# A change to a kernel

A Trainium2 kernel in Tile for eight cores. Each change is traced through the code before it is run; then its result is given, and at the end why.

## The inputs

From the reference program:

~~~python
kernel_name = 'mk_adj_resnorm_d4_adj_256_89f9fb'
~~~

The reference program's inputs, by name, type and shape, before any split over the cores:

~~~text
x: bfloat16 [16, 1024, 256]
adj: bfloat16 [16, 1024, 1024]
L0_gnn_W_q: bfloat16 [256, 256]
L0_gnn_W_k: bfloat16 [256, 256]
L0_gnn_W_v: bfloat16 [256, 256]
L0_gnn_W_e: bfloat16 [8, 1]
L0_gnn_W_o: bfloat16 [256, 256]
L1_gnn_gamma: bfloat16 [256]
L1_gnn_beta: bfloat16 [256]
L1_gnn_W_self: bfloat16 [256, 256]
L1_gnn_W_neigh: bfloat16 [256, 256]
L2_gnn_W_rel: bfloat16 [256, 256]
L2_gnn_b_rel: bfloat16 [256]
L2_gnn_W_root: bfloat16 [256, 256]
L2_gnn_ln_gamma: bfloat16 [256]
L2_gnn_ln_beta: bfloat16 [256]
L3_gnn_eps: bfloat16 [1]
L3_gnn_W1: bfloat16 [256, 512]
L3_gnn_b1: bfloat16 [512]
L3_gnn_W2: bfloat16 [512, 256]
L3_gnn_b2: bfloat16 [256]
~~~

## The kernel

This version passes the check below. Lines that stand in the diff are not repeated here, as marked.

~~~python
from collections import deque
from contextlib import ExitStack
import concourse.bass as bass
from concourse import mybir
from concourse.masks import make_identity
BF = mybir.dt.bfloat16
F32 = mybir.dt.float32
I32 = mybir.dt.int32
ACT = mybir.ActivationFunctionType
ALU = mybir.AluOpType
PSUM = bass.MemoryType.PSUM
BIG = 1e30
# ... lines 13 to 19 stand in the diff
def kernel(tc, ins, outs):
    with ExitStack() as es:
        _body(tc, tc.nc, ins, outs, es)
def _body(tc, nc, ins, outs, es):
    nc.scalar.preload_act_table_set("natural_log_exp_and_others")
    const = es.enter_context(tc.tile_pool(name="const", bufs=1))
    sb = es.enter_context(tc.tile_pool(name="sb", bufs=2))
    small = es.enter_context(tc.tile_pool(name="small", bufs=4))
    ps_ = es.enter_context(tc.tile_pool(name="ps", bufs=1, space=PSUM))
    def bank(shape, dt, tag="mm"):
        return ps_.tile(shape, dt, name=tag, tag=tag, bufs={"sc": 5, "mm": 2, "acc": 1}[tag])
    xnat = [const.tile([128, T, D], BF, name=f"x0_{b}") for b in range(NB)]
    nat = {}
    def load_x(b):
        nc.sync.dma_start(out=xnat[b][:], in_=ins["x"][b].rearrange("(p t) f -> p t f", t=T))
    def load_adj(b, c):
        nat[b, c] = sb.tile([128, 2, 1024], BF, name="nat", tag="nat", bufs=3)
        nc.sync.dma_start(out=nat[b, c][:], in_=ins["adj"][b].rearrange("(p t) j -> p t j", t=T)[:, 2 * c : 2 * c + 2, :])
    def load_w(name, kt, cols, eng, temp=False):
        w = sb.tile([128, kt, cols], BF, name="P", tag="P", bufs=8) if temp else const.tile([128, kt, cols], BF, name="w_" + name)
        eng.dma_start(out=w[:], in_=ins[name].rearrange("(k p) o -> p k o", p=128))
        return w
    load_x(0)
    we_b = const.tile([128, H], BF, name="we_b")
    nc.scalar.dma_start(out=we_b[:], in_=ins["L0_gnn_W_e"].rearrange("h o -> (o h)").partition_broadcast(128))
    wk, wq = (load_w("L0_gnn_W_" + c, 2, D, nc.scalar, True) for c in "kq")
    load_adj(0, 0)
    wv = load_w("L0_gnn_W_v", 2, D, nc.scalar, True)
    load_adj(0, 1)
    wo = load_w("L0_gnn_W_o", 2, D, nc.sync, True)
    load_adj(0, 2)
    warm = sb.tile([128, 512], BF, name="P", tag="P", bufs=8)
    nc.gpsimd.memset(warm[:], 0.0)
    ident = const.tile([128, 128], BF, name="ident")
    make_identity(nc, ident[:])
    pow2 = const.tile([128, H], F32, name="pow2")
    for h in range(H):
        nc.gpsimd.memset(pow2[:, h : h + 1], float(1 << h))
    eps_t = const.tile([128, 1], F32, name="eps_t")
    nc.gpsimd.memset(eps_t[:], EPS)
    vx = [const.tile([128, T, H, HD + 1], BF, name=f"vx{b}") for b in range(NB)]
    for b in range(NB):
        nc.gpsimd.memset(vx[b][:, :, :, HD : HD + 1], 1.0)
    wef = const.tile([128, H], F32, name="wef")
    neg = const.tile([128, H], F32, name="neg")
    sgn = const.tile([128, H], F32, name="sgn")
    mask = const.tile([128, 1], F32, name="mask")
    maski = const.tile([128, 1], I32, name="maski")
    diag = const.tile([128, H, 128], BF, name="diag")
    def edge_weights():
        nc.vector.tensor_copy(out=wef[:], in_=we_b[:])
        nc.vector.tensor_scalar(out=neg[:], in0=wef[:], scalar1=0.0, scalar2=None, op0=ALU.is_lt)
        nc.vector.tensor_scalar(out=sgn[:], in0=neg[:], scalar1=-2.0, scalar2=1.0, op0=ALU.mult, op1=ALU.add)
        nc.vector.tensor_tensor(out=neg[:], in0=neg[:], in1=pow2[:], op=ALU.mult)
        nc.vector.reduce_sum(out=mask[:], in_=neg[:], axis=mybir.AxisListType.X)
        nc.vector.tensor_copy(out=maski[:], in_=mask[:])
        nc.vector.tensor_tensor(out=wef[:], in0=wef[:], in1=sgn[:], op=ALU.mult)
        nc.vector.tensor_scalar(out=wef[:], in0=wef[:], scalar1=1e-20, scalar2=None, op0=ALU.max)
        nc.vector.tensor_tensor(out=wef[:], in0=wef[:], in1=sgn[:], op=ALU.mult)
        for h in range(H):
            nc.vector.tensor_scalar(out=diag[:, h, :], in0=ident[:], scalar1=wef[:, h : h + 1], scalar2=None, op0=ALU.mult)
    def signs(eng, heads):
        v = eng.value_load(maski[0:1, 0:1], min_val=0, max_val=255)
        return {h: eng.snap((v >> h) & 1, min_val=0, max_val=1) for h in heads}
    wT = {}
    def w_transpose(nm, w, eng, tag="sc"):
        ps = bank([128, 2, D], BF, tag)
        for kt in range(2):
            for ot in range(2):
                nc.tensor.transpose(ps[:, kt, ot * 128 : (ot + 1) * 128], w[:, ot, kt * 128 : (kt + 1) * 128], ident[:])
        wT[nm] = const.tile([128, 2, D], BF, name=f"wT{nm}")
        eng(out=wT[nm][:], in_=ps[:])
    adjT = [const.tile([128, T, 1024], BF, name=f"adjT{b}") for b in range(NB)]
    qT = [const.tile([128, 2, 1024], BF, name=f"qT{b}") for b in range(NB)]
    kT = [const.tile([128, 2, 1024], BF, name=f"kT{b}") for b in range(NB)]
    s_in = [const.tile([128, T], F32, name=f"s_in{b}") for b in range(NB)]
    s_out = [const.tile([128, T], F32, name=f"s_out{b}") for b in range(NB)]
    apn = {}
    for b in range(NB):
        nc.gpsimd.memset(s_out[b][:], 0.0)
    xT = [None] * NB
    def cp(e, out, in_):
        (nc.scalar.copy if e == "A" else nc.vector.tensor_copy)(out=out, in_=in_)
    def x_transpose(b, tag, e):
        xT[b] = sb.tile([128, 2, 1024], BF, name="xT", tag="xT", bufs=1)
        for f in range(2):
            ps = bank([128, 1024], BF, tag)
            for t in range(T):
                nc.tensor.transpose(ps[:, t * 128 : (t + 1) * 128], xnat[b][:, t, f * 128 : (f + 1) * 128], ident[:])
            cp(e[f], xT[b][:, f, :], ps[:])
    def proj(b, nm, hg, ih, tag, e):
        dst = (qT if nm == "q" else kT)[b]
        ps = bank([128, 512], F32, tag)
        sl = slice(ih * 512, (ih + 1) * 512)
        for k in range(2):
            nc.tensor.matmul(ps[:], wT[nm][:, k, hg * 128 : (hg + 1) * 128], xT[b][:, k, sl], start=(k == 0), stop=(k == 1))
        if nm == "k":
            cp(e, dst[:, hg, sl], ps[:])
        elif e == "A":
            nc.scalar.mul(out=dst[:, hg, sl], in_=ps[:], mul=HD**-0.5)
        else:
            nc.vector.tensor_scalar(out=dst[:, hg, sl], in0=ps[:], scalar1=HD**-0.5, scalar2=None, op0=ALU.mult)
    def vproj(b, j2, tag, e):
        ps = bank([128, 2, D], F32, tag)
        for u in range(2):
            for k in range(2):
                jt = j2 * 2 + u
                nc.tensor.matmul(ps[:, u, :], xT[b][:, k, jt * 128 : (jt + 1) * 128], wT["v"][:, k, :], start=(k == 0), stop=(k == 1))
        cp(e, vx[b][:, j2 * 2 : j2 * 2 + 2, :, 0:HD], ps[:].rearrange("p u (h d) -> p u h d", d=HD))
    def adj_T(b, c, u, tag, e):
        ps = bank([128, T, 128], BF, tag)
        for tj in range(T):
            nc.tensor.transpose(ps[:, tj, :], nat[b, c][:, u, bass.DynSlice(tj, 128, T)], ident[:])
        t = 2 * c + u
        cp(e, adjT[b][:, :, t * 128 : (t + 1) * 128], ps[:])
    def adj_mask(b, c, u, pool_an):
        if u == 0:
            apn[b, c] = sb.tile([128, 2, T, IB], BF, name="apn", tag="apn", bufs=2)
        src = adjT[b][:, :, (2 * c + u) * 128 : (2 * c + u + 1) * 128]
        us = slice(u * 128, (u + 1) * 128)
        m = sb.tile([128, T, 128], BF, name="msk", tag="msk", bufs=2)
        nc.vector.tensor_scalar(out=m[:], in0=src, scalar1=0.0, scalar2=-BIG, op0=ALU.is_equal, op1=ALU.mult)
        nc.vector.tensor_tensor(out=apn[b, c][:, 0, :, us], in0=src, in1=m[:], op=ALU.add)
        (nc.gpsimd if pool_an else nc.vector).tensor_tensor(out=apn[b, c][:, 1, :, us], in0=src, in1=m[:], op=ALU.subtract)
    def pool_sum(dst, src, n, length):
        t = sb.tile([128, 1024], F32, name="tree", tag="tree", bufs=1)
        v = t[:, 0 : n * length // 2].rearrange("p (n l) -> p n l", n=n)
        half = length // 2
        nc.gpsimd.tensor_tensor(out=v, in0=src[:, :, 0:half], in1=src[:, :, half:length], op=ALU.add)
        while half > 2:
            half //= 2
# ... lines 151 to 169 stand in the diff
    def attention(b):
        pend = deque()
        def av(n):
            while len(pend) > n:
                ib, hg, jp, r, p, acc = pend.popleft()
                for u in range(2):
                    for it in range(2):
                        first = jp == 0 and u == 0 and r == 0 and it == 0
                        last = jp == 3 and u == 1 and r == 3 and it == 1
                        if first:
                            acc.append(bank([128, 2, 4, HD + 1], F32, "acc"))
                        nc.tensor.matmul(acc[0][:, it, r, :], p[:, u, it * 128 : (it + 1) * 128], vx[b][:, jp * 2 + u, hg * 4 + r, :],
                                         start=first, stop=last, skip_group_check=True)
                if jp == 3 and r == 3:
                    w = rs[b][:, ib, hg, :, :]
                    nc.vector.reciprocal(out=w, in_=acc[0][:, :, :, HD])
                    nc.vector.tensor_tensor(out=att[b, ib][:, :, hg * 128 : (hg + 1) * 128].rearrange("p t (h d) -> p t h d", d=HD),
                                            in0=acc[0][:, :, :, 0:HD], in1=w.unsqueeze(3).to_broadcast([128, 2, 4, HD]), op=ALU.mult)
        for ib in range(4):
            isl = slice(ib * IB, (ib + 1) * IB)
            att[b, ib] = sb.tile([128, 2, D], BF, name="att", tag="att", bufs=3)
            for hg in range(2):
                acc = []
                for jp in range(4):
                    j0 = jp * 2
                    lag = len(pend)
                    sc = [None] * 4
                    def bias(r, sel):
                        return apn[b, ib][:, bass.ds(sel[hg * 4 + r], 1), j0 : j0 + 2, :].rearrange("p o j i -> p (o j) i")
                    for r in range(4):
                        sc[r] = bank([128, 2, IB], F32, "sc")
                        if r not in DVE_HEADS[b]:
                            nc.tensor.matmul(sc[r][:], diag[:, hg * 4 + r, :], bias(r, sel_pe), start=True, stop=False, skip_group_check=True)
                        if r < 3:
                            lag -= 1
                            av(max(lag, 2))
                    for u in range(2):
                        for r in range(4):
                            nc.tensor.matmul(sc[r][:, u, :], kT[b][32 * r : 32 * r + 32, hg, (j0 + u) * 128 : (j0 + u + 1) * 128],
                                             qT[b][32 * r : 32 * r + 32, hg, isl], start=(u == 0 and r in DVE_HEADS[b]), stop=(u == 1),
                                             tile_position=(32 * r, 0), skip_group_check=True)
                    av(2)
                    for r in range(4):
                        h = hg * 4 + r
                        if r in DVE_HEADS[b]:
                            nc.vector.scalar_tensor_tensor(out=sc[r][:], in0=bias(r, sel_dve), scalar=wef[:, h : h + 1], in1=sc[r][:], op0=ALU.mult, op1=ALU.add)
                    for r in range(4):
                        p = sb.tile([128, 2, IB], BF, name="P", tag="P", bufs=8)
                        nc.scalar.activation(out=p[:], in_=sc[r][:], func=ACT.Exp)
                        pend.append((ib, hg, jp, r, p, acc))
# ... lines 220 to 268 stand in the diff
            for u in range(2):
# ... lines 270 to 362 stand in the diff
            isl = slice(ih * 512, (ih + 1) * 512)
            ps = bank([128, 512], F32)
            for k in range(2):
                nc.tensor.matmul(ps[:], W["w1"][:, k, m * 128 : (m + 1) * 128], h3[:, k, isl], start=(k == 0), stop=(k == 1))
            if m % 2 == 0:
                nc.scalar.activation(out=hid[ih][:, m, :], in_=ps[:], func=ACT.Relu, bias=W["b1"][:, m : m + 1])
# ... lines 369 to 443 stand in the diff
        W["wn"], W["ws"] = load_w("L1_gnn_W_neigh", 2, D, nc.gpsimd), load_w("L1_gnn_W_self", 2, D, nc.gpsimd)
        def load_vec(name, kt):
            v = const.tile([128, kt], BF, name="v_" + name)
            nc.gpsimd.dma_start(out=v[:], in_=ins[name].rearrange("(k p) -> p k", p=128))
            vf = const.tile([128, kt], F32, name="vf_" + name)
            nc.gpsimd.tensor_copy(out=vf[:], in_=v[:])
            return vf
        W["g1"], W["be1"] = load_vec("L1_gnn_gamma", 2), load_vec("L1_gnn_beta", 2)
        W["wsum"] = const.tile([128, 2, D], BF, name="wsum")
        nc.gpsimd.tensor_tensor(out=W["wsum"][:], in0=W["ws"][:], in1=W["wn"][:], op=ALU.add)
        W["wrel"], W["wroot"] = load_w("L2_gnn_W_rel", 2, D, nc.gpsimd), load_w("L2_gnn_W_root", 2, D, nc.gpsimd)
# ... lines 455 to 465 stand in the diff
        nc.gpsimd.dma_start(out=epsb[:], in_=ins["L3_gnn_eps"][:].partition_broadcast(128))
        eps1 = const.tile([128, 1], F32, name="eps1")
# ... lines 468 to 539 stand in the diff
~~~

## The check

Each version is built for the chip and then run in the instruction-level simulator with its race detector on. The run must end, and the outputs must be finite and agree with the reference within bounds. A version can fail by a data race, a semaphore race, a deadlock, NaN or inf, wrong values, a read of memory that it has not written, or a refusal by the build. The simulator fills memory that was never written with NaN and refuses most reads of bytes that still belong to an earlier tile. Tile gives a tile its slot at its first write; tiles of one tag take their slots in the order in which the code first writes them, while other ready work may be reordered; a deadlock over slots is found when the kernel is built.

## Change 1, to the kernel above

~~~diff
--- before.py
+++ after.py
@@ -13,7 +13,7 @@
 EPS = 1e-5
 NB, T, D, H, HD = 2, 8, 256, 8, 32
 IB = 256
-DVE_HEADS = ((), (3,))
+DVE_HEADS = ((3,), (2, 3))
 def input_shard_spec():
     ax = ("core_a", "core_b", "hbm")
     return {"x": (ax, None, None), "adj": (ax, None, None)}
@@ -151,19 +151,18 @@
             nc.gpsimd.tensor_tensor(out=v[:, :, 0:half], in0=v[:, :, 0:half], in1=v[:, :, half : 2 * half], op=ALU.add)
         nc.gpsimd.tensor_tensor(out=dst, in0=v[:, :, 0], in1=v[:, :, 1], op=ALU.add)
     def degrees(b, c):
-        z2 = small.tile([128, 2], F32, name="dg2", tag="dg2")
-        pool_sum(z2[:], nat[b, c][:], 2, 1024)
-        inv_sqrt(s_in[b][:, 2 * c : 2 * c + 2], z2[:], 1.0, 2)
+        pool_sum(s_in[b][:, 2 * c : 2 * c + 2], nat[b, c][:], 2, 1024)
         z = small.tile([128, T], F32, name="dg", tag="dg")
         pool_sum(z[:], adjT[b][:, :, c * 256 : (c + 1) * 256], T, 256)
         nc.gpsimd.tensor_tensor(out=s_out[b][:], in0=z[:], in1=s_out[b][:], op=ALU.add)
-    def inv_sqrt(dst, src, sg, n):
+    def inv_sqrt(dst, sg, n):
         z = small.tile([128, n], F32, name="z", tag=f"z{n}")
-        nc.vector.tensor_scalar(out=z[:], in0=src, scalar1=0.0, scalar2=None, op0=ALU.is_equal)
-        nc.vector.tensor_tensor(out=dst, in0=src, in1=z[:], op=ALU.add)
+        nc.vector.tensor_scalar(out=z[:], in0=dst, scalar1=0.0, scalar2=None, op0=ALU.is_equal)
+        nc.vector.tensor_tensor(out=dst, in0=dst, in1=z[:], op=ALU.add)
+        nc.vector.tensor_scalar(out=z[:], in0=z[:], scalar1=-sg, scalar2=sg, op0=ALU.mult, op1=ALU.add)
         nc.scalar.activation(out=dst, in_=dst, func=ACT.Ln)
         nc.scalar.activation(out=dst, in_=dst, func=ACT.Exp, scale=-0.5)
-        nc.vector.tensor_scalar(out=z[:], in0=z[:], scalar1=-sg, scalar2=sg, op0=ALU.mult, op1=ALU.add)
+        yield
         nc.vector.tensor_tensor(out=dst, in0=dst, in1=z[:], op=ALU.mult)
     att = {}
     rs = [const.tile([128, 4, 2, 2, 4], F32, name=f"rs{b}") for b in range(NB)]
@@ -220,49 +219,64 @@
                     yield
         av(0)
         yield
-    def ln(y, xo, xh=None, act=False):
+    def ln(y, xo, xh=None):
+        n = 2 if xh is None else 4
         st = small.tile([128, 2, 6], F32, name="st", tag="st")
         mv = small.tile([128, 2, 2], F32, name="mv", tag="mv")
-        rstd = small.tile([128, 2], F32, name="rstd", tag="rstd")
+        ve = small.tile([128, 4], F32, name="ve", tag="ve")
         nmr = small.tile([128, 2], F32, name="nmr", tag="nmr")
         for u in range(2):
             nc.vector.bn_stats(out=st[:, u, :], in_=y[:, u, :])
             nc.vector.bn_aggr(out=mv[:, u, :], in_=st[:, u, :])
-        nc.scalar.activation(out=rstd[:], in_=mv[:, :, 1], func=ACT.Ln, bias=eps_t[:])
-        nc.scalar.activation(out=rstd[:], in_=rstd[:], func=ACT.Exp, scale=-0.5)
-        nc.vector.scalar_tensor_tensor(out=nmr[:], in0=mv[:, :, 0], scalar=-1.0, in1=rstd[:], op0=ALU.mult, op1=ALU.mult)
-        for u in range(2):
-            if act:
-                nc.scalar.activation(out=xo[:, u, :], in_=y[:, u, :], func=ACT.Identity, scale=rstd[:, u : u + 1], bias=nmr[:, u : u + 1])
-            else:
-                nc.vector.tensor_scalar(out=xo[:, u, :], in0=y[:, u, :], scalar1=rstd[:, u : u + 1], scalar2=nmr[:, u : u + 1], op0=ALU.mult, op1=ALU.add)
+        nc.vector.tensor_scalar(out=ve[:, 0:2], in0=mv[:, :, 1], scalar1=EPS, scalar2=None, op0=ALU.add)
         if xh is not None:
-            r2 = small.tile([128, 2], F32, name="r2", tag="r2")
-            nc.vector.tensor_tensor(out=r2[:], in0=rstd[:], in1=rstd[:], op=ALU.mult)
-            nc.vector.tensor_tensor(out=r2[:], in0=r2[:], in1=mv[:, :, 1], op=ALU.mult)
-            nc.scalar.activation(out=r2[:], in_=r2[:], func=ACT.Ln, bias=eps_t[:])
-            nc.scalar.activation(out=r2[:], in_=r2[:], func=ACT.Exp, scale=-0.5)
+            nc.vector.reciprocal(out=ve[:, 2:4], in_=ve[:, 0:2])
+            nc.vector.tensor_tensor(out=ve[:, 2:4], in0=ve[:, 2:4], in1=mv[:, :, 1], op=ALU.mult)
+            nc.vector.tensor_scalar(out=ve[:, 2:4], in0=ve[:, 2:4], scalar1=EPS, scalar2=None, op0=ALU.add)
+        nc.scalar.activation(out=ve[:, 0:n], in_=ve[:, 0:n], func=ACT.Ln)
+        nc.scalar.activation(out=ve[:, 0:n], in_=ve[:, 0:n], func=ACT.Exp, scale=-0.5)
+        yield
+        nc.vector.scalar_tensor_tensor(out=nmr[:], in0=mv[:, :, 0], scalar=-1.0, in1=ve[:, 0:2], op0=ALU.mult, op1=ALU.mult)
+        for u in range(2):
+            nc.vector.tensor_scalar(out=xo[:, u, :], in0=y[:, u, :], scalar1=ve[:, u : u + 1], scalar2=nmr[:, u : u + 1], op0=ALU.mult, op1=ALU.add)
+        if xh is not None:
             for u in range(2):
-                nc.vector.tensor_scalar(out=xh[:, u, :], in0=xo[:, u, :], scalar1=r2[:, u : u + 1], scalar2=None, op0=ALU.mult)
+                nc.vector.tensor_scalar(out=xh[:, u, :], in0=xo[:, u, :], scalar1=ve[:, 2 + u : 3 + u], scalar2=None, op0=ALU.mult)
     class Lazy(dict):
         def __init__(self, tag, shape, bufs):
             self.tag, self.shape, self.bufs = tag, shape, bufs
         def __missing__(self, b):
             self[b] = sb.tile(self.shape, BF, name=self.tag, tag=self.tag, bufs=self.bufs)
             return self[b]
-    x1 = x2 = x3 = xo4 = Lazy("xs", [128, T, D], 2)
-    hT = [Lazy("hT", [128, 2, 1024], 2)] * 2
+    xs = Lazy("xs", [128, T, D], 2)
+    hT = Lazy("hT", [128, 2, 1024], 2)
     us = [Lazy("us", [128, T, D], 3) for _ in range(2)]
     W = {}
+    done = set()
+    chains = []
+    def start(ch):
+        next(ch)
+        chains.append(ch)
     def tsl(c):
         return slice(2 * c, 2 * c + 2)
-    def to_T(b, l, c, src, g, be):
+    def new(tag, dt, bufs):
+        return sb.tile([128, 2, D], dt, name=tag, tag=tag, bufs=bufs)
+    def to_T(b, c, src, g, be, e):
         ps = bank([128, 2, 256], BF)
         for f in range(2):
             for u in range(2):
                 nc.tensor.transpose(ps[:, f, u * 128 : (u + 1) * 128], src[:, u, f * 128 : (f + 1) * 128], ident[:])
         for f in range(2):
-            nc.vector.tensor_scalar(out=hT[l][b][:, f, c * 256 : (c + 1) * 256], in0=ps[:, f, :], scalar1=g[:, f : f + 1], scalar2=be[:, f : f + 1], op0=ALU.mult, op1=ALU.add)
+            dst = hT[b][:, f, c * 256 : (c + 1) * 256]
+            if e == "A":
+                nc.scalar.activation(out=dst, in_=ps[:, f, :], func=ACT.Identity, scale=g[:, f : f + 1], bias=be[:, f : f + 1])
+            else:
+                nc.vector.tensor_scalar(out=dst, in0=ps[:, f, :], scalar1=g[:, f : f + 1], scalar2=be[:, f : f + 1], op0=ALU.mult, op1=ALU.add)
+    def weight_mm(ps, b, c, w, start=True, stop=True):
+        for u in range(2):
+            t = 2 * c + u
+            for k in range(2):
+                nc.tensor.matmul(ps[:, u, :], hT[b][:, k, t * 128 : (t + 1) * 128], w[:, k, :], start=start and k == 0, stop=stop and k == 1)
     def post(b, c):
         ps = bank([128, 2, 256], BF)
         for f in range(2):
@@ -270,93 +284,125 @@
                 nc.tensor.transpose(ps[:, f, u * 128 : (u + 1) * 128], att[b, c][:, u, f * 128 : (f + 1) * 128], ident[:])
         aT = sb.tile([128, 2, 256], BF, name="aT", tag="aT")
         nc.vector.tensor_copy(out=aT[:], in_=ps[:])
-        yield
+        isq = inv_sqrt(s_in[b][:, 2 * c : 2 * c + 2], 1.0, 2)
+        next(isq)
+        yield 0.3
         ps = bank([128, 2, D], F32)
         for u in range(2):
             for k in range(2):
                 nc.tensor.matmul(ps[:, u, :], aT[:, k, u * 128 : (u + 1) * 128], wT["o"][:, k, :], start=(k == 0), stop=(k == 1))
-        y = sb.tile([128, 2, D], F32, name="y", tag="y", bufs=2)
+        y, xh = new("y", F32, 2), new("xh", BF, 3)
+        next(isq, None)
         nc.vector.tensor_tensor(out=y[:], in0=ps[:], in1=xnat[b][:, tsl(c), :], op=ALU.add)
-        xh = sb.tile([128, 2, D], BF, name="xh", tag="xh", bufs=3)
-        ln(y, x1[b][:, tsl(c), :], xh)
-        yield
-        to_T(b, 0, c, xh, W["g1"], W["be1"])
-        yield
+        l = ln(y, xs[b][:, tsl(c), :], xh)
+        next(l)
+        yield 0.55
+        next(l, None)
+        yield 0.05
+        to_T(b, c, xh, W["g1"], W["be1"], "D")
+        yield 0.3
         ps = bank([128, 2, D], F32)
-        for u in range(2):
-            for k in range(2):
-                t = 2 * c + u
-                nc.tensor.matmul(ps[:, u, :], hT[0][b][:, k, t * 128 : (t + 1) * 128], W["wn"][:, k, :], start=(k == 0), stop=(k == 1))
+        weight_mm(ps, b, c, W["wn"])
         for u in range(2):
             t = 2 * c + u
             nc.vector.tensor_scalar(out=us[0][b][:, t, :], in0=ps[:, u, :], scalar1=s_in[b][:, t : t + 1], scalar2=None, op0=ALU.mult)
-        yield
-    def layer1(b):
-        inv_sqrt(s_out[b][:], s_out[b][:], -1.0, T)
+        done.add(("post", b, c))
+        yield 0.55
+    def chain1(b, c, ps, w):
+        for u in range(2):
+            t = 2 * c + u
+            nc.vector.scalar_tensor_tensor(out=w[:, u, :], in0=ps[:, u, :], scalar=s_out[b][:, t : t + 1], in1=w[:, u, :], op0=ALU.mult, op1=ALU.add)
+        yield
+        a = new("a", F32, 2)
+        nc.scalar.activation(out=a[:], in_=w[:], func=ACT.Abs)
+        nc.scalar.activation(out=a[:], in_=a[:], func=ACT.Exp, scale=-1.0)
+        nc.scalar.activation(out=a[:], in_=a[:], func=ACT.Ln, bias=1.0)
+        nc.vector.scalar_tensor_tensor(out=w[:], in0=w[:], scalar=0.0, in1=xs[b][:, tsl(c), :], op0=ALU.max, op1=ALU.add)
+        yield
+        y, xh = new("y", F32, 2), new("xh", BF, 3)
+        nc.vector.tensor_tensor(out=y[:], in0=w[:], in1=a[:], op=ALU.add)
+        l = ln(y, xs[b][:, tsl(c), :], xh)
+        next(l)
+        yield
+        next(l, None)
+        yield
+        to_T(b, c, xh, W["g2"], W["be2"], "A")
+        yield
+        ps = bank([128, 2, D], F32)
+        weight_mm(ps, b, c, W["wrel"])
+        nc.scalar.copy(out=us[1][b][:, tsl(c), :], in_=ps[:])
+        done.add(("l1", b, c))
+    def chain2(b, c, ps):
+        y, xx = new("y", F32, 2), new("xx", BF, 2)
+        nc.vector.tensor_scalar(out=xx[:], in0=xs[b][:, tsl(c), :], scalar1=2.0, scalar2=None, op0=ALU.mult)
+        nc.vector.scalar_tensor_tensor(out=y[:], in0=ps[:], scalar=0.0, in1=xx[:], op0=ALU.max, op1=ALU.add)
+        l = ln(y, xs[b][:, tsl(c), :])
+        next(l)
+        yield
+        next(l, None)
+        done.add(("l2", b, c))
+    def chain3(b, c, ps):
+        y = new("y", F32, 2)
+        nc.vector.tensor_tensor(out=y[:], in0=ps[:], in1=xs[b][:, tsl(c), :], op=ALU.add)
+        l = ln(y, xs[b][:, tsl(c), :])
+        next(l)
+        yield
+        next(l, None)
+        done.add(("l3", b, c))
+        if c % 2 == 1:
+            gather(b, c // 2)
+    def all_done(*key):
+        return all(key + (c,) in done for c in range(4))
+    def layers(b):
+        while not all_done("post", b):
+            yield 0
+        isq = inv_sqrt(s_out[b][:], -1.0, T)
+        next(isq)
+        yield 0.05
+        next(isq, None)
         for c in range(4):
-            w = sb.tile([128, 2, D], F32, name="w", tag="w", bufs=2)
+            w = new("w", F32, 3)
             ps = bank([128, 2, D], F32)
-            for u in range(2):
-                t = 2 * c + u
-                for k in range(2):
-                    nc.tensor.matmul(ps[:, u, :], hT[0][b][:, k, t * 128 : (t + 1) * 128], W["wsum"][:, k, :], start=(k == 0), stop=(k == 1))
+            weight_mm(ps, b, c, W["wsum"])
             nc.scalar.copy(out=w[:], in_=ps[:])
-            yield
+            yield 0.55
             ps = bank([128, 2, D], F32)
             for u in range(2):
                 t = 2 * c + u
                 for jt in range(T):
                     nc.tensor.matmul(ps[:, u, :], adjT[b][:, jt, t * 128 : (t + 1) * 128], us[0][b][:, jt, :], start=(jt == 0), stop=(jt == T - 1))
-                yield
-            for u in range(2):
-                t = 2 * c + u
-                nc.vector.scalar_tensor_tensor(out=w[:, u, :], in0=ps[:, u, :], scalar=s_out[b][:, t : t + 1], in1=w[:, u, :], op0=ALU.mult, op1=ALU.add)
-            a = sb.tile([128, 2, D], F32, name="a", tag="a", bufs=2)
-            nc.scalar.activation(out=a[:], in_=w[:], func=ACT.Abs)
-            nc.scalar.activation(out=a[:], in_=a[:], func=ACT.Exp, scale=-1.0)
-            nc.scalar.activation(out=a[:], in_=a[:], func=ACT.Ln, bias=1.0)
-            nc.vector.scalar_tensor_tensor(out=w[:], in0=w[:], scalar=0.0, in1=x1[b][:, tsl(c), :], op0=ALU.max, op1=ALU.add)
-            y = sb.tile([128, 2, D], F32, name="y", tag="y", bufs=2)
-            nc.vector.tensor_tensor(out=y[:], in0=w[:], in1=a[:], op=ALU.add)
-            xh = sb.tile([128, 2, D], BF, name="xh", tag="xh", bufs=3)
-            ln(y, x2[b][:, tsl(c), :], xh)
-            yield
-            to_T(b, 1, c, xh, W["g2"], W["be2"])
-            yield
-            ps = bank([128, 2, D], F32)
-            for u in range(2):
-                t = 2 * c + u
-                for k in range(2):
-                    nc.tensor.matmul(ps[:, u, :], hT[1][b][:, k, t * 128 : (t + 1) * 128], W["wrel"][:, k, :], start=(k == 0), stop=(k == 1))
-            nc.scalar.copy(out=us[1][b][:, tsl(c), :], in_=ps[:])
-            yield
-    def layer2(b):
+                if u == 1:
+                    start(chain1(b, c, ps, w))
+                yield 1.05
+        while not all_done("l1", b):
+            yield 0
         for c in range(4):
-            xx = sb.tile([128, 2, D], BF, name="xx", tag="xx", bufs=2)
-            nc.gpsimd.tensor_tensor(out=xx[:], in0=x2[b][:, tsl(c), :], in1=x2[b][:, tsl(c), :], op=ALU.add)
             ps = bank([128, 2, D], F32)
             for u in range(2):
                 t = 2 * c + u
                 nc.tensor.matmul(ps[:, u, :], one_row[:], W["brel"][:], start=True, stop=False)
                 for k in range(2):
-                    nc.tensor.matmul(ps[:, u, :], hT[1][b][:, k, t * 128 : (t + 1) * 128], W["wroot"][:, k, :], start=False, stop=False)
+                    nc.tensor.matmul(ps[:, u, :], hT[b][:, k, t * 128 : (t + 1) * 128], W["wroot"][:, k, :], start=False, stop=False)
                 for jt in range(T):
                     nc.tensor.matmul(ps[:, u, :], adjT[b][:, jt, t * 128 : (t + 1) * 128], us[1][b][:, jt, :], start=False, stop=(jt == T - 1))
-                yield
-            y = sb.tile([128, 2, D], F32, name="y", tag="y", bufs=2)
-            nc.vector.scalar_tensor_tensor(out=y[:], in0=ps[:], scalar=0.0, in1=xx[:], op0=ALU.max, op1=ALU.add)
-            ln(y, x3[b][:, tsl(c), :])
-            yield
-    def layer3(b):
+                if u == 1:
+                    start(chain2(b, c, ps))
+                yield 1.45
+        while not all_done("l2", b):
+            yield 0
+        x3 = xs[b]
         h3 = sb.tile([128, 2, 1024], BF, name="h3", tag="xT", bufs=1)
         hid = {}
         def agg(ih, f):
             ps = bank([128, 512], F32)
             for jt in range(T):
-                nc.tensor.matmul(ps[:], x3[b][:, jt, f * 128 : (f + 1) * 128], adjT[b][:, jt, ih * 512 : (ih + 1) * 512], start=(jt == 0), stop=False)
+                nc.tensor.matmul(ps[:], x3[:, jt, f * 128 : (f + 1) * 128], adjT[b][:, jt, ih * 512 : (ih + 1) * 512], start=(jt == 0), stop=False)
+                if jt == 3:
+                    yield 1.05
             for u in range(4):
-                nc.tensor.matmul(ps[:, u * 128 : (u + 1) * 128], x3[b][:, ih * 4 + u, f * 128 : (f + 1) * 128], W["eident"][:], start=False, stop=(u == 3))
+                nc.tensor.matmul(ps[:, u * 128 : (u + 1) * 128], x3[:, ih * 4 + u, f * 128 : (f + 1) * 128], W["eident"][:], start=False, stop=(u == 3))
             cp("AD"[f], h3[:, f, ih * 512 : (ih + 1) * 512], ps[:])
+            yield 1.35
         def hidden(ih, m):
             if m == 0:
                 hid[ih] = sb.tile([128, 4, 512], BF, name="hid", tag="hid", bufs=1)
@@ -369,75 +415,36 @@
             else:
                 nc.vector.tensor_scalar(out=hid[ih][:, m, :], in0=ps[:], scalar1=W["b1"][:, m : m + 1], scalar2=0.0, op0=ALU.add, op1=ALU.max)
         def final(c):
-            xb = sb.tile([128, 2, D], F32, name="xb", tag="xb", bufs=2)
-            nc.gpsimd.tensor_tensor(out=xb[:], in0=x3[b][:, tsl(c), :], in1=W["b2"][:].unsqueeze(1).to_broadcast([128, 2, D]), op=ALU.add)
             ps = bank([128, 2, D], F32)
             for u in range(2):
-                t = 2 * c + u
+                nc.tensor.matmul(ps[:, u, :], one_row[:], W["b2"][:], start=True, stop=False)
                 for m in range(4):
-                    nc.tensor.matmul(ps[:, u, :], hid[c // 2][:, m, (t % 4) * 128 : (t % 4 + 1) * 128], W["w2"][:, m, :], start=(m == 0), stop=(m == 3))
-            y = sb.tile([128, 2, D], F32, name="y", tag="y", bufs=2)
-            nc.vector.tensor_tensor(out=y[:], in0=ps[:], in1=xb[:], op=ALU.add)
-            ln(y, xo4[b][:, tsl(c), :])
+                    nc.tensor.matmul(ps[:, u, :], hid[c // 2][:, m, ((2 * c + u) % 4) * 128 : ((2 * c + u) % 4 + 1) * 128], W["w2"][:, m, :], start=False, stop=(m == 3))
+            start(chain3(b, c, ps))
         for args in ((0, 0), (0, 1), (1, 0)):
-            agg(*args)
-            yield
+            yield from agg(*args)
         for m in range(4):
             hidden(0, m)
-            yield
-        agg(1, 1)
-        yield
+            yield 0.55
+        yield from agg(1, 1)
         for c in range(2):
             final(c)
-            yield
-        gather(b, 0)
+            yield 1.3
         for m in range(4):
             hidden(1, m)
-            yield
+            yield 0.55
         for c in range(2, 4):
             final(c)
-            yield
-        gather(b, 1)
-        yield
+            yield 1.3
     dst = outs[0].rearrange("(r b) (p t) f -> b p r (t f)", b=NB, t=T)
     def gather(b, hf):
         ev = sb.tile([128, 8, 4 * D], BF, name="ev", tag="ev", bufs=1)
         with tc.collective(replica_groups=[list(range(8))], shared_outs=[ev[:]], sems=1) as cc:
             (recv,) = cc.sems
-            n = cc.remote_dma_broadcast_einops(ev[:], xo4[b][:, hf * 4 : hf * 4 + 4, :].rearrange("p t f -> p (t f)"), remote_sem=recv, repeat="R p f -> S p R f")
+            n = cc.remote_dma_broadcast_einops(ev[:], xs[b][:, hf * 4 : hf * 4 + 4, :].rearrange("p t f -> p (t f)"), remote_sem=recv, repeat="R p f -> S p R f")
             cc.wait_inc(recv, n, acquire=[ev[:]])
         for q in range(2):
             nc.sync.dma_start(out=dst[b][:, 4 * q : 4 * q + 4, hf * 4 * D : (hf + 1) * 4 * D], in_=ev[:, 4 * q : 4 * q + 4, :])
-    with tc.manual_schedule(engines={mybir.EngineType.PE, mybir.EngineType.Activation, mybir.EngineType.DVE}):
-        for _ in range(11):
-            ps = bank([128, 512], F32, "mm")
-            nc.tensor.matmul(ps[:], warm[:, 0:128], warm[:], start=True, stop=True)
-        edge_weights()
-        x_transpose(0, "sc", "DA")
-        w_transpose("k", wk, nc.scalar.copy)
-        w_transpose("q", wq, nc.vector.tensor_copy)
-        proj(0, "k", 0, 0, "sc", "A")
-        proj(0, "q", 0, 0, "sc", "D")
-        adj_T(0, 0, 0, "sc", "A")
-        adj_mask(0, 0, 0, False)
-        adj_T(0, 0, 1, "sc", "A")
-        adj_mask(0, 0, 1, False)
-        proj(0, "k", 0, 1, "sc", "A")
-        w_transpose("v", wv, nc.scalar.copy)
-        sel_pe = signs(nc.tensor, range(H))
-        vproj(0, 0, "mm", "A")
-        vproj(0, 1, "mm", "A")
-        proj(0, "q", 1, 0, "mm", "D")
-        proj(0, "k", 1, 0, "mm", "A")
-        vproj(0, 2, "mm", "A")
-        vproj(0, 3, "mm", "D")
-        proj(0, "k", 1, 1, "mm", "D")
-        w_transpose("o", wo, nc.scalar.copy, "mm")
-    dve_h = set(DVE_HEADS[0]) | set(DVE_HEADS[1])
-    sel_dve = signs(nc.vector, [h for h in range(H) if h % 4 in dve_h])
-    def rest0():
-        yield from call(proj, 0, "q", 0, 1, "mm", "D")
-        yield from call(proj, 0, "q", 1, 1, "mm", "D")
     one_row = const.tile([128, 128], BF, name="one_row")
     def load_rest():
         load_x(1)
@@ -455,11 +462,10 @@
         W["w1"], W["w2"] = load_w("L3_gnn_W1", 2, 512, nc.gpsimd), load_w("L3_gnn_W2", 4, D, nc.gpsimd)
         W["g2"], W["be2"] = load_vec("L2_gnn_ln_gamma", 2), load_vec("L2_gnn_ln_beta", 2)
         W["b1"] = load_vec("L3_gnn_b1", 4)
-        W["b2"] = const.tile([128, D], BF, name="b2")
-        nc.gpsimd.dma_start(out=W["b2"][:], in_=ins["L3_gnn_b2"][:].partition_broadcast(128))
-        W["brel"] = const.tile([128, D], BF, name="brel")
-        nc.gpsimd.memset(W["brel"][:], 0.0)
-        nc.gpsimd.dma_start(out=W["brel"][0:1, :], in_=ins["L2_gnn_b_rel"][:].unsqueeze(0))
+        for key, name in (("b2", "L3_gnn_b2"), ("brel", "L2_gnn_b_rel")):
+            W[key] = const.tile([128, D], BF, name=key)
+            nc.gpsimd.memset(W[key][:], 0.0)
+            nc.gpsimd.dma_start(out=W[key][0:1, :], in_=ins[name][:].unsqueeze(0))
         nc.gpsimd.memset(one_row[:], 0.0)
         nc.gpsimd.memset(one_row[0:1, :], 1.0)
         epsb = const.tile([128, 1], BF, name="epsb")
@@ -468,72 +474,89 @@
         nc.gpsimd.tensor_scalar(out=eps1[:], in0=epsb[:], scalar1=1.0, scalar2=None, op0=ALU.add)
         W["eident"] = const.tile([128, 128], BF, name="eident")
         nc.gpsimd.tensor_scalar(out=W["eident"][:], in0=ident[:], scalar1=eps1[:], scalar2=None, op0=ALU.mult)
-    def call(fn, *a):
+    es.enter_context(tc.manual_schedule(engines={mybir.EngineType.PE, mybir.EngineType.Activation, mybir.EngineType.DVE, mybir.EngineType.Pool}))
+    for _ in range(11):
+        ps = bank([128, 512], F32, "mm")
+        nc.tensor.matmul(ps[:], warm[:, 0:128], warm[:], start=True, stop=True)
+    edge_weights()
+    x_transpose(0, "sc", "DA")
+    w_transpose("k", wk, nc.scalar.copy)
+    w_transpose("q", wq, nc.vector.tensor_copy)
+    proj(0, "k", 0, 0, "sc", "A")
+    proj(0, "q", 0, 0, "sc", "D")
+    for u in range(2):
+        adj_T(0, 0, u, "sc", "A")
+        adj_mask(0, 0, u, False)
+    proj(0, "k", 0, 1, "sc", "A")
+    w_transpose("v", wv, nc.scalar.copy)
+    sel_pe = signs(nc.tensor, range(H))
+    dve_h = set(DVE_HEADS[0]) | set(DVE_HEADS[1])
+    sel_dve = signs(nc.vector, [h for h in range(H) if h % 4 in dve_h])
+    vproj(0, 0, "mm", "A")
+    vproj(0, 1, "mm", "A")
+    proj(0, "q", 1, 0, "mm", "D")
+    proj(0, "k", 1, 0, "mm", "A")
+    vproj(0, 2, "mm", "A")
+    vproj(0, 3, "mm", "D")
+    proj(0, "k", 1, 1, "mm", "D")
+    degrees(0, 0)
+    load_rest()
+    load_adj(0, 3)
+    def after(step, gen):
+        while state["step"] < step:
+            yield 0
+        yield from gen
+    def unit(cost, fn, *a):
         fn(*a)
-        yield
-    def seq(*gens):
-        for g in gens:
-            yield from g
+        yield cost
     def prep_chunk(b, c):
         for u in range(2):
-            yield from call(adj_T, b, c, u, "mm", "D")
-            adj_mask(b, c, u, True)
-        yield from call(degrees, b, c)
-        if b == 0:
-            load_adj(1, c)
+            adj_T(b, c, u, "mm", "D")
+            yield 0.55
+            adj_mask(b, c, u, False)
+            if u:
+                degrees(b, c)
+                n = 4 * b + c + 3
+                if n < 8:
+                    load_adj(n // 4, n % 4)
+            yield 0.05
+    def rest0():
+        yield from unit(0.55, proj, 0, "q", 0, 1, "mm", "D")
+        yield from unit(0.55, proj, 0, "q", 1, 1, "mm", "D")
+        yield from unit(0.3, w_transpose, "o", wo, nc.vector.tensor_copy, "mm")
     def prep_x1():
-        yield from call(x_transpose, 1, "mm", "DD")
+        yield from unit(1.05, x_transpose, 1, "mm", "DD")
         for nm in "kq":
             for hg in range(2):
                 for ih in range(2):
-                    yield from call(proj, 1, nm, hg, ih, "mm", "D")
+                    yield from unit(0.55, proj, 1, nm, hg, ih, "mm", "D")
         for j2 in range(4):
-            yield from call(vproj, 1, j2, "mm", "D")
-    queue = deque()
-    def background(n):
-        while n > 0 and queue:
-            try:
-                next(queue[0])
-                n -= 1
-            except StopIteration:
-                queue.popleft()
-    def run(att_gen, steps, per):
-        acc = 0.0
-        for _ in range(steps):
-            next(att_gen, None)
-            acc += per
-            background(int(acc))
-            acc -= int(acc)
-    load_rest()
-    a0, a1 = attention(0), attention(1)
-    queue.extend([call(load_adj, 0, 3), prep_chunk(0, 1), rest0(), call(degrees, 0, 0), call(load_adj, 1, 0)])
-    run(a0, 8, 1.1)
-    background(100)
-    queue.extend([prep_chunk(0, 2), prep_x1()])
-    run(a0, 2, 1.25)
-    queue.appendleft(post(0, 0))
-    run(a0, 6, 1.25)
-    queue.appendleft(prep_chunk(0, 3))
-    run(a0, 2, 2.0)
-    queue.appendleft(post(0, 1))
-    queue.append(prep_chunk(1, 0))
-    run(a0, 8, 2.0)
-    queue.appendleft(post(0, 2))
-    run(a0, 7, 2.0)
-    background(100)
-    queue.extend([post(0, 3), prep_chunk(1, 1), layer1(0)])
-    run(a1, 8, 2.2)
-    queue.appendleft(prep_chunk(1, 2))
-    run(a1, 2, 2.2)
-    queue.appendleft(post(1, 0))
-    queue.extend([layer2(0), layer3(0)])
-    run(a1, 6, 2.2)
-    queue.appendleft(prep_chunk(1, 3))
-    run(a1, 2, 2.2)
-    queue.appendleft(post(1, 1))
-    run(a1, 8, 2.2)
-    queue.appendleft(post(1, 2))
-    run(a1, 7, 2.2)
-    for _ in seq(post(1, 3), layer1(1), layer2(1), layer3(1)):
-        background(1)
-    background(1000)
+            yield from unit(0.55, vproj, 1, j2, "mm", "D")
+    state = {"step": 0}
+    tasks = [after(8 * (4 * b + c - 1), prep_chunk(b, c)) for b in range(NB) for c in range(4) if b + c] + [rest0()]
+    tasks += [after(8 * (4 * b + c + 1) + 2, post(b, c)) for b in range(NB) for c in range(4)]
+    tasks += [after(6, prep_x1()), layers(0), layers(1)]
+    def tick(budget):
+        for ch in list(chains):
+            if next(ch, "end") == "end":
+                chains.remove(ch)
+        left = budget
+        for t in list(tasks):
+            while left > 0:
+                c = next(t, None)
+                if c is None:
+                    tasks.remove(t)
+                    break
+                if c == 0:
+                    break
+                left -= c
+        return left
+    credit = 0.0
+    for b in range(NB):
+        for g, _ in enumerate(attention(b)):
+            state["step"] = 32 * b + min(g + 1, 32)
+            credit = min(credit + (0.75, 1.5)[b], 3.0)
+            credit = tick(credit)
+    state["step"] = 100
+    while tasks or chains:
+        tick(1.0)
~~~

### Trace

1. Hunks, in order.
- `DVE_HEADS` gains head 3 for batch 0 and head 2 for batch 1. It touches `sc` banks and `sel_dve`.
- `degrees` sums straight into `s_in`. `inv_sqrt` works in place and becomes a generator.
- `ln` becomes a generator with a `ve` tile. `hT` is one Lazy. `to_T` may use the scalar engine.
- `post`, `chain1`, `chain2`, `chain3` and `layers` replace the layer functions. `w` has 3 slots, and `xb`, `r2`, `rstd`, `dg2` go.
- `b2` becomes a row, added by matmul with `one_row`.
- `manual_schedule` now covers nearly everything and includes Pool. A credit loop, `tick`, replaces the queue.

2. Heads on the vector engine. For r=3 in batch 0 the diagonal matmul is skipped, and the score matmul has `start=(u == 0 and r in DVE_HEADS[b])`. The u=0 write clears the bank's bits and writes columns 0..255. The u=1 write has start False and finds clear bits in 256..511, so it overwrites, as the Trainium skill's PSUM page states. The bias is then added by `scalar_tensor_tensor(out=sc[r][:] ...)`, which has one PSUM input and an SBUF bias. `sel_dve` is keyed by h with h%4 in {2,3}: 2, 3, 6, 7. The lookup `sel[hg*4+r]` hits those keys. Closed.

3. Is `s_in` transformed before it is summed? `post(0,0)` starts at step 10, while `degrees(0,0)` is emitted before the loop. `degrees(b,c)` sits in `prep_chunk(b,c)`, gated at 8*(4b+c-1), and post is gated at 8*(4b+c+1)+2. `next(isq)` makes z, Ln and Exp, and `next(isq, None)` multiplies by z before `us[0]` reads the scalar. For `s_out`, sg=-1 gives z*1-1, so the sign is as before. `layers` waits for all four posts, so all degrees are in.

4. `ln`. With xh, `ve[:,2:4]` = var/(var+EPS)+EPS, then Ln and Exp(-0.5) over 0:4. That equals the old second normalisation. Without xh, n=2 and only the written columns 0:2 are read. Each caller does `next(l)` then `next(l, None)`, so the second half runs.

5. Does emission meet its deadlines? A batch's attention gives 33 yields. In batch 0 the credit is 33*0.75 = 24.75. Due by then: three chunks 3.6, `prep_chunk(1,0)` 1.2, `rest0` 1.4, three posts 5.25, `prep_x1` 1.05+12*0.55 = 7.65, total 19.1. `prep_x1` finishes around step 22, so `qT[1]`, `kT[1]`, `vx[1]` precede attention(1). `prep_chunk(0,1)` costs 1.2 and is done by about step 2, before step 8. The other chunks lead the list and meet their eight steps.

6. `post(0,0)` at 10: is `att[0,0]` written? pend ends each trip with six entries. Trip g=8 pops four, leaving r=2 and r=3 of g=7, and g=9 pops those. State becomes 10 after g=9. The gate fits exactly. `post(0,3)` at 34 follows the closing `av(0)`, and `post(1,3)` at 66 runs only after `state["step"] = 100`.

7. Slots of `P` (8). `wo` is now transposed in `rest0`, after attention has begun. Trip 0 adds four p tiles; trip 1 drains to two and then adds four, giving six. With `wo` that is seven, so no cycle. `apn` (2): chunk (0,2) is gated at step 8, after the last read of `apn[0,0]` at g=7. `nat` (3): `load_adj(0,3)` follows `degrees(0,0)`, and n=4b+c+3 reuses the slot of the chunk just finished.

8. Can `mm` (2 banks) lock up under fixed order? Held across yields: the `ps` of `layers` between u=0 and u=1, and `agg` after jt==3. Every `post`, `prep_chunk` and chain bank is read before its yield; `start` runs chain1's reads of ps at once. So one bank is held and one is transient. Could layers(0) and layers(1) both hold one? layers(1) gets budget only when layers(0) yields 0 or ends, and it needs `post(1,3)`, after step 64.

9. Where is layers(0) then? Credit in batch 1 is about 52, of which 9.4 goes to posts and chunks, and several units are lost waiting for `l1`. Layers 1 and 2 cost 10.6 and 11.6, so by step 64 layers(0) is past the `l2` wait. From there its yields are all positive, and it ends before layers(1) matters. Two held banks do not occur.

10. `y` (2 slots). A chain holds y over one tick; chains run oldest first, so the older frees before the newer takes. Two chain2 starts in a tick would need about 2.9 of budget from mid-pair, and carry stays at or below 1.5 while layers has work. After the `l1` wait with 3.0: 1.45, start, 0.1 left, next u=0, so one start. One post may add one y. Two in all. `w`: starts are 2.65 apart and w dies two ticks after its start, so three suffice. `xh` has at most two live of three, `a` one or two.

11. In-place layers. `chain1(c)` rewrites `hT[b]` columns c only after `wsum` matmuls on c are emitted. `us` has four tiles in three slots, with `us[0][0]` dead after layer 1 and `us[1][1]` first written far later. chain3 overwrites `xs` after `yield from agg(1, 1)`, the last reader across chunks. `hid[1]` follows `final(0)` and `final(1)`, and `h3` follows `prep_x1`'s readers of `xT`. `rest0` stands ahead of `prep_x1`, so `xT[0]` is read first.

12. `b2` row: memset, then row 0 by DMA, all before use; `one_row` is zero but row 0. The u=1 start clears bits of a finished u=0 group only, and nothing accumulates there afterwards. The operands are bf16 in SBUF.

13. Pool in fixed order: `degrees(0,0)`, `load_rest`, later degrees, then gathers. `gather(b,0)` is emitted after chain3(1), with chain3(0) already finished since chains advance in order. The wait on `recv` blocks Pool, but no later Pool work feeds an earlier send. How the collective's own instructions sit under the fixed order is not printed.

14. Space: `w` adds 2 KiB, `xb` frees 4 KiB, and the small tiles change little. Net is smaller.

15. Weighing: no fault followed to a failure. The riskiest access is a third `mm` bank or third `y` under fixed order, closed by reads before each yield and by the task order. A pass is forecast, with residual doubt over the collective under Pool's fixed order.

Verdict before the run: it passes the check (chance of passing: 77 in 100).

### Result

The version passed the check.

## Why change 1 passed

A near version deadlocked:

~~~text
concourse.bass_interp.DeadlockException: Deadlock detected!
Tile apn_2739 (needed by I-2742, InstTensorTensor from kernel.py::142) is waiting for a slot of tag 'apn' (without tag= or offset=, a tile's tag is its name) of pool 'sb' (bufs=2); all of that tag's slots are held by apn_1749, apn_2184.
Tile mm_2794 (needed by I-2795, InstMatmult from kernel.py::276) is waiting for a slot of tag 'mm' (without tag= or offset=, a tile's tag is its name) of pool 'ps' (bufs=2); all of that tag's slots are held by mm_2651, mm_2744.
If the tiles on a line above must be live at the same time, raise bufs= for their tag or give some of them another tag.
[cut]
~~~

From that version to this one:

~~~diff
--- before.py
+++ after.py
@@ -255,4 +255,7 @@
     done = set()
     chains = []
+    def start(ch):
+        next(ch)
+        chains.append(ch)
     def tsl(c):
         return slice(2 * c, 2 * c + 2)
@@ -370,5 +373,5 @@
                     nc.tensor.matmul(ps[:, u, :], adjT[b][:, jt, t * 128 : (t + 1) * 128], us[0][b][:, jt, :], start=(jt == 0), stop=(jt == T - 1))
                 if u == 1:
-                    chains.append(chain1(b, c, ps, w))
+                    start(chain1(b, c, ps, w))
                 yield 1.05
         while not all_done("l1", b):
@@ -384,5 +387,5 @@
                     nc.tensor.matmul(ps[:, u, :], adjT[b][:, jt, t * 128 : (t + 1) * 128], us[1][b][:, jt, :], start=False, stop=(jt == T - 1))
                 if u == 1:
-                    chains.append(chain2(b, c, ps))
+                    start(chain2(b, c, ps))
                 yield 1.45
         while not all_done("l2", b):
@@ -418,5 +421,5 @@
                 for m in range(4):
                     nc.tensor.matmul(ps[:, u, :], hid[c // 2][:, m, ((2 * c + u) % 4) * 128 : ((2 * c + u) % 4 + 1) * 128], W["w2"][:, m, :], start=False, stop=(m == 3))
-            chains.append(chain3(b, c, ps))
+            start(chain3(b, c, ps))
         for args in ((0, 0), (0, 1), (1, 0)):
             yield from agg(*args)
@@ -551,8 +554,9 @@
     credit = 0.0
     for b in range(NB):
-        for _ in attention(b):
-            state["step"] += 1
+        for g, _ in enumerate(attention(b)):
+            state["step"] = 32 * b + min(g + 1, 32)
             credit = min(credit + (0.75, 1.5)[b], 3.0)
             credit = tick(credit)
+    state["step"] = 100
     while tasks or chains:
         tick(1.0)
~~~

The easiest break is the two `apn` slots. `prep_chunk(1, 2)` is gated at step 40, and its first `apn` write reuses the slot of `apn[1, 0]`, last read in trip g=7 of batch 1. `attention` yields 33 times: 4·2·4 trips and one after `av(0)`. `state["step"] = 32 * b + min(g + 1, 32)` absorbs the extra yield, so step 40 arrives only after g=7 is emitted.

The near version's `state["step"] += 1` entered batch 1 at 33 and reached 40 after g=6. DVE could then receive the `apn` add ahead of g=7's `scalar_tensor_tensor`, which reads `apn[1, 0]`. With DVE kept in program order, each waits for the other. The message's `apn` line names such an add, with both slots held. Which chunk it was, (1, 2) or (1, 3), is not printed; both gates come one trip early.

The `mm` line is likely partly a knock-on: the waiting matmul is in `weight_mm`, and the adjacency evacuations also run on DVE. A chain1 that was only appended kept its PSUM bank unread until the next `tick`. `start` emits chain1's reads of `ps` at once, leaving one bank across a yield. The rule, fixed order against slot order, comes from the code and the message.

On a chip. No chip run of this version is shown, and a pass in the simulator leaves that open.

The trace in hindsight. Steps 7 and 8 decided it: the `apn` gate and `start`. Step 7 tested the gate only in batch 0; step 5 counted 33 yields but no step showed why batch 1's gates stay aligned, so the clamp that mattered was missed.

False: step 6, "pend ends each trip with six entries": trip 0 ends with four. Step 13, "The wait on `recv` blocks Pool": `cc.wait_inc` without `block_collective=True` executes nothing and holds no engine.

Step 9's end of layers(0) was estimated, not counted. The pass settles the doubt over the collective under Pool's fixed order for the build and simulator only.

To carry over. When a fixed engine order is driven by a step counter, count the generator's extra yields and test each gate against the last read of the slot it reuses, in every batch. Check also that a PSUM bank's reads are emitted before other work can ask for more banks than the tag has slots left.
